# A change to a kernel

A Trainium2 kernel in raw Bass. Each change is traced through the code before it is run; then its result is given, and at the end why.

## The inputs

From the reference program:

~~~python
kernel_name = 'mk_seq_postln_d2_jaxref_r8_29ec37'
~~~

The reference program's inputs, by name, type and shape:

~~~text
L0_attn_resid_pre: float32 [8, 256, 128]
L0_attn_W_Q: float32 [16, 128, 64]
L0_attn_b_Q: float32 [16, 64]
L0_attn_W_K: float32 [16, 128, 64]
L0_attn_b_K: float32 [16, 64]
L0_attn_W_V: float32 [16, 128, 64]
L0_attn_b_V: float32 [16, 64]
L0_attn_W_O: float32 [16, 64, 128]
L0_attn_b_O: float32 [128]
L0_attn_ln1_w: float32 [128]
L0_attn_ln1_b: float32 [128]
L0_attn_ln2_w: float32 [128]
L0_attn_ln2_b: float32 [128]
L0_ffn_Wr: float32 [128, 16]
L0_ffn_br: float32 [16]
L0_ffn_W1: float32 [16, 128, 256]
L0_ffn_b1: float32 [16, 256]
L0_ffn_W2: float32 [16, 256, 128]
L0_ffn_b2: float32 [16, 128]
L1_attn_W1: float32 [1, 128]
L1_attn_b1: float32 [128]
L1_attn_W2: float32 [256, 128]
L1_ffn_wqkv: float32 [2, 128, 1536]
L1_ffn_q_scale: float32 [2, 64]
L1_ffn_k_scale: float32 [2, 64]
L1_ffn_wo: float32 [2, 512, 128]
L1_ffn_ln_g: float32 [2, 128]
L1_ffn_ln_b: float32 [2, 128]
L1_ffn_w1: float32 [2, 128, 682]
L1_ffn_b1: float32 [2, 682]
L1_ffn_w2: float32 [2, 341, 128]
L1_ffn_b2: float32 [2, 128]
~~~

## The kernel

This version passes the check below. Parts that the changes do not touch are left out, as marked.

~~~python
import concourse.bass as bass
from concourse import mybir
from contextlib import ExitStack
F32 = mybir.dt.float32
BF16 = mybir.dt.bfloat16
I32 = mybir.dt.int32
ALU = mybir.AluOpType
ACT = mybir.ActivationFunctionType
AX = mybir.AxisListType
P = 128
D = 128
B, S = 8, 256
TB = S // P
NT = B * TB
CH = 4
NC = NT // CH
EPS = 1e-5
H0, DH = 16, 64
PAIRS0 = H0 // 2
SLOTS = B * PAIRS0
# ... lines 21 to 26 stand in the diff
HID = 341
FCH = [(0, 128), (128, 128), (256, HID - 256)]
SCRATCH = 11264
NEG = -1e30
R_BQ, R_BK, R_BV, R_BO, R_LN1W, R_LN1B, R_CB1 = 0, 8, 16, 24, 25, 26, 27
R_B1, R_LV = 28, 60
LV = 8
FREE = 1
def build_program(nc, A, out):
    with ExitStack() as ctx:
        def sb(name, shape, dt=F32):
            return ctx.enter_context(nc.sbuf_tensor(name, shape, dt))
        def sem(name):
            return ctx.enter_context(nc.semaphore(name))
        psum = ctx.enter_context(nc.psum_tensor("psum", [P, 8, 512], F32))
        def bank(k):
            return psum[:, k, :]
        ident = sb("ident", [P, P])
        identb = sb("identb", [P, P], BF16)
        causal = sb("causal", [P, P])
        band0 = sb("band0", [P, 2, P], BF16)
        band1 = sb("band1", [P, 2, 192], BF16)
        shift = sb("shift", [P, P])
# ... lines 50 to 55 stand in the diff
        bo_all = sb("bo_all", [P, D])
        w_qkv0 = sb("w_qkv0", [P, PAIRS0, WCOLS])
        w_o0 = sb("w_o0", [P, PAIRS0, D])
        ln2w = sb("ln2w", [P, D])
        ln2b = sb("ln2b", [P, D])
        w_r = sb("w_r", [P, NE])
        br = sb("br", [P, NE])
        b2e = sb("b2e", [NE, D])
        w1c = sb("w1c", [P, D])
        w2c = sb("w2c", [P, 2, D])
        wqkv1 = sb("wqkv1", [P, 3 * INNER])
        wo1 = sb("wo1", [P, PAIRS1, D])
        wf1 = sb("wf1", [P, 2 * HID])
        wf2 = sb("wf2", [P, 3, D])
# ... lines 70 to 74 left out
        stream = sb("stream", [P, 3 * NT, D])
        x3 = stream[:, 0:NT, :]
        acc = stream[:, NT:2 * NT, :]
        x0 = stream[:, 2 * NT:3 * NT, :]
        x5 = x0
        big = sb("big", [P, SLOTS * S])
        zT = big[:, :].rearrange("p (g n) -> p g n", n=S)
        scratch = sb("scratch", [P, SCRATCH])
# ... lines 83 to 96 left out
        def from_big(*dims):
            return carve(0, dims)
        def from_scratch(*dims):
            return carve(1, dims)
        xT = sb("xT", [P, NT * P])
        comb = sb("comb", [P, NT, NE])
# ... lines 103 to 106 left out
        x_in = sem("x_in")
        w_in = sem("w_in")
        rows_zero = sem("rows_zero")
        rows_in = [sem(f"rows_in{i}") for i in range(2)]
        qkv_in, wo_in, bias_in = sem("qkv_in"), sem("wo_in"), sem("bias_in")
        const_ready = sem("const_ready")
        vec_ps = sem("vec_ps")
        vec_ready = sem("vec_ready")
        bo_ps = sem("bo_ps")
        phase_done = sem("phase_done")
# ... lines 117 to 123 left out
        a_var, a_rstd, a_xn, a_tr, a_xt = (sem(f"a_{n}") for n in ("var", "rstd", "xn", "tr", "xt"))
        xn = x3
        bv_wide = acc[:, 0:PAIRS0, :]
        bv_ready = sem("bv_ready")
        bo_ready = sem("bo_ready")
# ... lines 129 to 131 left out
        kZ = [from_scratch(2, S) for i in range(2)]
        vS = [from_scratch(TB, P) for i in range(2)]
        pr = [from_scratch(TB, 2, S) for i in range(2)]
        pt = [from_scratch(TB * S) for i in range(2)]
        mx = from_scratch(4)
# ... lines 137 to 142 stand in the diff
                                    "pt0", "pt1", "z", "zsb"))
        def score_bank(s, t):
            return bank(2 * s + t)
        def slot_live(g):
            return not isinstance(g, int) or 0 <= g < SLOTS
        def later(count):
            return not isinstance(count, int) or count > 0
        def run_slots(eng, slot):
            full = (2, SLOTS - 4)
            for g in range(-3, full[0]):
                slot(g, g % 2, g // 2)
            with eng.Fori(0, (full[1] - full[0]) // 2) as i:
                for s in range(2):
                    slot(i * 2 + (full[0] + s), s, i + full[0] // 2)
            for g in range(full[1], SLOTS):
                slot(g, g % 2, g // 2)
        at[1] = 0
        mid = [from_scratch(CH, D) for i in range(2)]
        uC = [from_scratch(CH, D) for i in range(2)]
        lg = from_scratch(NT, NE)
        ex = from_scratch(NT, NE)
        rmax = from_scratch(NT)
        rsum = from_scratch(NT)
        m8 = from_scratch(NT, 8)
        top2 = from_scratch(NT, 8)
# ... lines 168 to 183 stand in the diff
        x2 = [from_big(TB, D) for _ in range(4)]
        sqj = two(from_big, TB, D)
        ssq = two(from_big, TB)
        mq = two(from_big, TB)
        rn = two(from_big, TB)
        nrm = two(from_big, TB, D)
        xnT = [from_big(2 * S) for _ in range(4)]
        rel = two(from_big, TB * S)
        zb = two(from_big, S)
        az = two(from_big, S)
        sp = two(from_big, S)
        (e_var, e_rstd, e_x2, e_ssq, e_mq, e_rn, e_nrm, e_xnps, e_xn, e_sim, e_rel, e_ctr, e_zb, e_log, e_sp,
         e_o, e_y, e_yvar, e_yrstd, e_x3) = (sem(f"e_{n}") for n in (
# ... lines 197 to 204 left out
        v1 = two(from_big, TB, INNER)
        sq1 = two(from_big, INNER)
        t1 = two(from_big, INNER)
        t2 = two(from_big, INNER)
        qk = [two(from_big, 2 * INNER) for _ in range(2)]
        q1T = two(from_big, PAIRS1, S)
        k1Z = two(from_big, PAIRS1, 2, S)
# ... lines 212 to 231 left out
        (f_xc, f_xT, f_hT, f_qk, f_sq, f_rot, f_add, f_ss, f_rk, f_kn, f_rq, f_rq8, f_vps, f_v, f_tr, f_trs,
         f_s, f_nb, f_e, f_p, f_t, f_pt0, f_pt1, f_z, f_zsb, f_wo, f_xm, f_sh, f_var, f_rstd, f_hn,
         f_h2ps, f_h2, f_g, f_a, f_gl, f_hg, f_w2, f_x, f_zero, f_wqk, f_wv, f_wwo, f_wf1, f_wf2) = (
             sem(f"f_{n}") for n in (
# ... lines 236 to 238 left out
        layer_in = sem("layer_in")
        h_var, h_rstd, h_out = sem("h_var"), sem("h_rstd"), sem("h_out")
# ... lines 241 to 262 left out
        def run_steps(eng, step, after=None):
# ... lines 264 to 276 left out
        out_sem = sem("out_sem")
# ... lines 278 to 280 left out
        def _(sp_):
            sp_.dma_start(x0[:], A["L0_attn_resid_pre"].rearrange("b (t p) d -> p (b t) d", p=P)).then_inc(x_in, 16)
# ... lines 283 to 285 left out
            for r, name in ((R_BQ, "Q"), (R_BK, "K"), (R_BV, "V")):
                sp_.dma_start(vrows[0][r:r + PAIRS0, :], A[f"L0_attn_b_{name}"].rearrange("(a two) k -> a (two k)", two=2)
                              ).then_inc(rows_in[0], 16)
            for j, name in enumerate("QKV"):
                for h in range(2):
                    o = j * P + h * DH
                    sp_.dma_start(w_qkv0[:, :, o:o + DH],
                                  A[f"L0_attn_W_{name}"].rearrange("(a two) d k -> two d a k", two=2)[h]).then_inc(qkv_in, 16)
            sp_.dma_start(w_o0[:], A["L0_attn_W_O"].rearrange("h k d -> (h k) d").rearrange("(a p) d -> p a d", p=P)
                          ).then_inc(wo_in, 16)
            sp_.dma_start(bo_all[:], A["L0_attn_b_O"].partition_broadcast(P)).then_inc(bias_in, 16)
# ... lines 297 to 322 stand in the diff
            sp_.wait_ge(layer_in, 32)
            n_in = [32]
            def second(dst, src_):
                sp_.dma_start(dst, src_).then_inc(layer_in, 16)
                n_in[0] += 16
            for ready in (f_wqk, f_wv, f_wwo, f_wf1, f_wf2):
                sp_.sem_inc(ready, B)
# ... lines 330 to 333 left out
            sp_.sem_inc(f_wqk, B)
# ... lines 335 to 337 left out
            sp_.sem_inc(f_wv, B)
# ... lines 339 to 341 left out
            sp_.sem_inc(f_wwo, B)
            sp_.wait_ge(f_hg, B)
            second(lv[:], vec[:, R_LV + LV:R_LV + 2 * LV])
            layer1_load(second, 1, ("f1",))
            sp_.wait_ge(layer_in, n_in[0])
            sp_.sem_inc(f_wf1, B)
# ... lines 348 to 350 left out
            sp_.sem_inc(f_wf2, B)
# ... lines 352 to 357 left out
        def _(pool):
            pool.memset(mhalf[:], -0.5)
            pool.memset(onecol[:], 1.0)
            pool.memset(ident[:], 0.0)
# ... lines 362 to 367 left out
            pool.affine_select(out=ident[:], in_=ident[:], compare_op=ALU.not_equal, fill=1.0, base=0,
                               pattern=[[-1, P]], channel_multiplier=1)
            pool.affine_select(out=causal[:], in_=causal[:], compare_op=ALU.is_ge, fill=0.0, base=0,
                               pattern=[[-1, P]], channel_multiplier=1)
            pool.affine_select(out=band0[:], in_=band0[:], compare_op=ALU.is_ge, fill=NEG, base=0,
                               pattern=[[0, 2], [-1, P]], channel_multiplier=1)
            pool.affine_select(out=band1[:], in_=band1[:], compare_op=ALU.is_ge, fill=NEG, base=WIN,
                               pattern=[[0, 2], [-1, 192]], channel_multiplier=1)
            pool.affine_select(out=shift[:], in_=shift[:], compare_op=ALU.not_equal, fill=1.0, base=1,
                               pattern=[[-1, P]], channel_multiplier=1)
            pool.affine_select(out=carry[:], in_=carry[:], compare_op=ALU.not_equal, fill=1.0,
                               base=-(P - 1), pattern=[[-1, P]], channel_multiplier=1)
            pool.drain()
            pool.affine_select(out=band0[:], in_=band0[:], compare_op=ALU.is_ge, fill=NEG, base=WIN,
                               pattern=[[0, 2], [1, P]], channel_multiplier=-1)
# ... lines 383 to 388 stand in the diff
                pool.tensor_tensor(rstd[:, c, :], ve[:, c, :], mhalf[:, 0:CH], ALU.pow).then_inc(a_rstd, 1)
            end_phase(pool, 1)
            for s in range(2):
                pool.memset(kZ[s][64:P, 0, :], 0.0)
                pool.memset(kZ[s][0:64, 1, :], 0.0)
            pool.drain().then_inc(b_zero, 1)
            def rows(r, n, src, w=P):
                pool.dma_start(vrows[1][r:r + n, 0:w], src).then_inc(rows_in[1], 16)
            rows(R_B1, NE * KE, A["L0_ffn_b1"].rearrange("e (k p) -> (e k) p", p=P))
            for la in range(LAYERS):
                rows(R_LV + LV * la, 1, A["L1_ffn_ln_g"][la:la + 1, :])
                rows(R_LV + LV * la + 1, 1, A["L1_ffn_ln_b"][la:la + 1, :])
                for half in range(2):
                    for c, (o, w) in enumerate(FCH):
                        rows(R_LV + LV * la + 2 + 3 * half + c, 1,
                             A["L1_ffn_b1"][la:la + 1, half * HID + o:half * HID + o + w], w)
            def load(dst, src):
                pool.dma_start(dst, src).then_inc(w_in, 16)
            load(ln2w[:], A["L0_attn_ln2_w"].partition_broadcast(P))
            load(w_r[:], A["L0_ffn_Wr"])
            load(br[:], A["L0_ffn_br"].partition_broadcast(P))
            load(b2e[:], A["L0_ffn_b2"])
            load(w1c[:], A["L1_attn_W1"].rearrange("a d -> (a d)").partition_broadcast(P))
            load(w2c[:], A["L1_attn_W2"].rearrange("(a p) d -> p a d", p=P))
            load(tab[:], A["tables"].rearrange("j (t p) k -> p j t k", p=P))
            for j, name in enumerate(("q", "k")):
                load(qks[:, j], A[f"L1_ffn_{name}_scale"].rearrange("a b -> (a b)").partition_broadcast(P)
# ... lines 416 to 419 left out
            pool.tensor_tensor(x3, x0, bo_all[:].unsqueeze(1).to_broadcast([P, NT, D]), ALU.add)
            pool.drain()
            pool.tensor_tensor(x0, x0, ln2b[:].unsqueeze(1).to_broadcast([P, NT, D]), ALU.add)
            pool.drain().then_inc(c_x0, 1)
            end_phase(pool, 2)
            pool.memset(top2[:], -1.0)
# ... lines 426 to 429 left out
            for q in range(NC + 1):
                if q < NC:
                    pool.wait_ge(c_mid, q + 1)
                    pool.tensor_tensor(uC[q % 2], mid[q % 2], x0[:, q * CH:(q + 1) * CH, :], ALU.add).then_inc(c_u, 1)
                    pool.wait_ge(c_var, c_count(q, 0))
                    ln_rstd(q, 0)
# ... lines 436 to 445 stand in the diff
                pool.tensor_tensor(rstd[:, b % 2, 0:TB], ve[:, b % 2, 0:TB], mhalf[:, 0:TB], ALU.pow).then_inc(e_rstd, 1)
            def inverse_norm0(b):
                pool.wait_ge(e_mq, b + 1)
                pool.tensor_tensor(rn[b % 2][:], mq[b % 2][:], mhalf[:, 0:TB], ALU.pow).then_inc(e_rn, 1)
# ... lines 450 to 471 left out
            def copy_x(m):
# ... lines 473 to 476 left out
                pool.tensor_copy(xc[:], stream[:, bass.ds(m * TB, TB), :]).then_inc(f_xc, 1)
            def add_rot(m, s, i):
# ... lines 479 to 482 left out
                pool.tensor_tensor(qk[s][t][:, j * INNER:(j + 1) * INNER], t1[i % 2], t2[i % 2],
                                   ALU.add).then_inc(f_add, 1)
# ... lines 485 to 490 left out
            def scale_keys(m, s):
                pool.drain()
                for t in range(TB):
                    kk = qk[s][t][:, INNER:].rearrange("p (h k) -> p h k", h=H1)
                    last = pool.tensor_tensor(kk, kk, rqk[:, t, H1:].unsqueeze(2).to_broadcast([P, H1, DH]), ALU.mult)
                last.then_inc(f_kn, 1)
# ... lines 497 to 518 left out
        def _(act):
# ... lines 520 to 524 left out
            act.activation(bv_wide, vec[:, R_BV:R_BV + PAIRS0].unsqueeze(2).to_broadcast([P, PAIRS0, P]),
                           ACT.Copy).then_inc(bv_ready, 1)
# ... lines 527 to 531 left out
            act.wait_ge(b_zero, 2)
            def qk_out(g, s):
# ... lines 534 to 537 left out
                act.activation(kZ[s][0:64, 0, :], bank(6)[0:64, S:2 * S], ACT.Identity,
                               bias=wst[s][0:64, 3 * P + 1:3 * P + 2])
                act.activation(kZ[s][64:P, 1, :], bank(6)[64:P, S:2 * S], ACT.Identity,
                               bias=wst[s][64:P, 3 * P + 1:3 * P + 2]).then_inc(b_qksb, 1)
            def expo(g, s, t):
# ... lines 543 to 545 left out
                for h in range(2):
                    last = act.activation(pr[s][:, t, h, :], score_bank(s, t)[:, h * S:(h + 1) * S], ACT.Exp,
                                          bias=nb[s][:, 2 * t + h:2 * t + h + 1], scale=DH ** -0.5,
                                          accum_out=sm[s][:, 2 * t + h:2 * t + h + 1])
                last.then_inc(b_e, 1)
            def probs_out(g):
# ... lines 552 to 554 left out
                act.activation(pt[0][:], bank(4), ACT.Copy).then_inc(b_pt0, 1)
            def z_out(g):
                act.wait_ge(b_z, g + 1)
                apart(act)
                act.activation(zT[:, g, :], bank(4)[:, 0:S], ACT.Copy).then_inc(b_zsb, 1)
            def slot(g, s, h):
                if slot_live(g): probs_out(g)
                if slot_live(g + 1): expo(g + 1, 1 - s, 0)
                if slot_live(g + 1): expo(g + 1, 1 - s, 1)
                if slot_live(g): z_out(g)
                if slot_live(g + 3): qk_out(g + 3, 1 - s)
            run_slots(act, slot)
# ... lines 567 to 600 stand in the diff
                act.wait_ge(e_x2, b + 1)
                for t in range(TB):
                    last = act.activation(sqj[b % 2][:, t, :], x2[b % 4][:, t, :], ACT.Square,
                                          accum_out=ssq[b % 2][:, t:t + 1])
                last.then_inc(e_ssq, 1)
            def turned_out0(b):
# ... lines 607 to 609 left out
                act.activation(xnT[b % 4][:], bank(b % 2), ACT.Copy).then_inc(e_xn, 1)
# ... lines 611 to 613 left out
            def counter_out(b):
# ... lines 615 to 618 left out
                act.activation(z, bank(4 + b % 2)[:, 0:S], ACT.Identity, bias=vec[:, R_CB1:R_CB1 + 1])
# ... lines 620 to 624 left out
                act.activation(a, a, ACT.Ln, bias=onecol[:]).then_inc(e_log, 1)
# ... lines 626 to 633 left out
            def shift_in(m, s):
# ... lines 635 to 638 left out
                act.activation(hT[s][64:P, 1:S], bank(5)[64:P, 0:S - 1], ACT.Copy).then_inc(f_hT, 1)
# ... lines 640 to 644 left out
            def value_out(m, s, t):
# ... lines 646 to 648 left out
                act.activation(v1[s][:, t, :], bank(4 + t), ACT.Copy).then_inc(f_v, 1)
            def turned_out(m, s, u):
# ... lines 651 to 655 left out
                if u % 2:
                    act.activation(q1T[s][:, a:a + 2, :], src, ACT.Copy).then_inc(f_trs, 1)
                else:
                    act.activation(k1Z[s][0:64, a:a + 2, 0, :], src[0:64], ACT.Copy)
                    act.activation(k1Z[s][64:P, a:a + 2, 1, :], src[64:P], ACT.Copy).then_inc(f_trs, 1)
            def expo(m, s, a):
# ... lines 662 to 665 left out
                for t in range(TB):
                    for h in range(2):
# ... lines 668 to 671 left out
                        last = act.activation(o, src, ACT.Exp, bias=nb1[k][:, t, h:h + 1],
                                              scale=rq8[s][:, t, 2 * a + h:2 * a + h + 1],
                                              accum_out=sm1[k][:, t, h:h + 1])
                last.then_inc(f_e, 1)
            def probs_out(m, a):
                act.wait_ge(f_t, m * 4 + a + 1)
                act.activation(pt1[0][:], bank(2)[:, 0:3 * P], ACT.Copy).then_inc(f_pt0, 1)
            def z_out(m, s, a):
# ... lines 680 to 682 left out
                act.activation(oT1[s][:, a, :], bank(2)[:, 0:S], ACT.Copy).then_inc(f_zsb, 1)
            def normed_out(m):
                act.wait_ge(f_wf1, m + 1)
                act.wait_ge(f_h2ps, m + 1)
                act.activation(h2T[:], bank(6)[:, 0:S], ACT.Identity,
                               scale=lv[:, 0:1], bias=lv[:, 1:2]).then_inc(f_h2, 1)
            def gelus(m):
# ... lines 690 to 692 left out
                for c, (o, w) in enumerate(FCH):
                    last = act.activation(gl[0:w, c, :], hidden_bank(1, c), ACT.Gelu, bias=lv[0:w, 5 + c:6 + c])
                last.then_inc(f_gl, 1)
# ... lines 696 to 723 left out
        def _(pe):
            pe.wait_ge(const_ready, 1)
            pe.wait_ge(rows_in[0], 16 * N_ROWS[0])
            pe.transpose(bank(7)[:, 0:P], vrows[0][:], ident[:]).then_inc(vec_ps, 1)
# ... lines 728 to 739 left out
            pe.wait_ge(b_zero, 2)
            def project(g, s, turn):
                pe.wait_ge(staged[s], (turn + 1) * 32)
# ... lines 743 to 788 left out
            def attn_out0(c):
                if c >= 2:
                    pe.wait_ge(c_mid, c - 1)
                else:
                    pe.wait_ge((b_qksb, b_vsb)[c], SLOTS)
# ... lines 794 to 799 left out
                mm.then_inc(c_o, 1)
# ... lines 801 to 804 left out
            def turn_x1(c):
# ... lines 806 to 810 left out
                mm.then_inc(c_xtps, 1)
            pe.wait_ge(rows_in[1], 16 * N_ROWS[1])
            pe.transpose(bank(0)[:, 0:P], vrows[1][:], ident[:]).then_inc(vec_ps, 1)
# ... lines 814 to 816 left out
            def logits(c):
                pe.wait_ge(c_xt, c + 1)
                for t in range(c * CH, (c + 1) * CH):
                    mm = pe.matmul(bank(2)[:, t * NE:(t + 1) * NE], xT[:, t * P:(t + 1) * P], w_r[:],
# ... lines 821 to 827 left out
            def turn_comb(c):
                pe.wait_ge(c_comb, 1)
                if c:
                    pe.wait_ge(c_ct, c)
                for t in range(CH):
                    mm = pe.transpose(bank(6)[0:NE, t * P:(t + 1) * P], comb[:, c * CH + t, :], ident[:])
                mm.then_inc(c_ctps, 1)
            def bias_out(c):
                pe.wait_ge(c_ct, c + 1)
                if c:
                    pe.wait_ge(c_acc, c)
                for t in range(CH):
# ... lines 840 to 878 stand in the diff
                if b >= 2:
                    pe.wait_ge(e_xn, b - 1)
                for t in range(TB):
                    pe.transpose(bank(b % 2)[:, t * P:(t + 1) * P], x2[b % 4][:, t, :], ident[:])
                    mm = pe.transpose(bank(b % 2)[:, S + t * P:S + (t + 1) * P], nrm[b % 2][:, t, :], ident[:])
# ... lines 884 to 1074 left out
        def _(dve):
            def ln_stats(src, n, k, ready):
# ... lines 1077 to 1082 left out
                dve.tensor_scalar(ve[:, k, 0:n], mv[:, k, 0:n, 1], EPS, None, ALU.add).then_inc(ready, 1)
            def ln_apply(dst, src, n, k):
                for t in range(n):
                    last = dve.tensor_scalar(dst(t), src(t), mv[:, k, t, 0:1], rstd[:, k, t:t + 1],
                                             ALU.subtract, ALU.mult)
                return last
# ... lines 1089 to 1091 left out
            for c in range(NC + 1):
                if c < NC:
                    ln_stats(lambda t: x0[:, c * CH + t, :], CH, c, a_var)
                if c:
                    dve.wait_ge(a_rstd, c)
# ... lines 1097 to 1102 stand in the diff
            dve.wait_ge(bias_in, 32)
            dve.wait_ge(bo_ps, 1)
            dve.tensor_tensor(bo_all[:], bo_all[:], bank(5)[:, 0:D], ALU.add).then_inc(bo_ready, 1)
            mask = causal[:].unsqueeze(1).to_broadcast([P, 2, P])
            def neg_max(g, s):
                dve.wait_ge(b_s, g + 1)
                s0, s1 = (score_bank(s, t).rearrange("p (h n) -> p h n", h=2) for t in range(TB))
                dve.tensor_tensor(s0[:, :, 0:P], s0[:, :, 0:P], mask, ALU.mult)
                dve.tensor_tensor(s1[:, :, P:S], s1[:, :, P:S], mask, ALU.mult)
                dve.drain()
                dve.tensor_reduce(mx[:, 0:2], s0[:, :, 0:P], AX.X, ALU.max)
                dve.tensor_reduce(mx[:, 2:4], s1, AX.X, ALU.max)
                dve.drain()
                dve.tensor_scalar(nb[s][:, 0:2], mx[:, 0:2], -DH ** -0.5, 0.0, ALU.mult, ALU.min)
                dve.tensor_scalar(nb[s][:, 2:4], mx[:, 2:4], -DH ** -0.5, None, ALU.mult).then_inc(b_nb, 1)
            def normalise(g, s):
# ... lines 1119 to 1121 left out
                for t in range(TB):
                    for h in range(2):
                        last = dve.tensor_scalar(pr[s][:, t, h, :], pr[s][:, t, h, :], rs[:, 2 * t + h:2 * t + h + 1],
                                                 None, ALU.mult)
                last.then_inc(b_p, 1)
# ... lines 1127 to 1152 left out
            def mid_stats(c):
                dve.wait_ge(c_o, c + 1)
# ... lines 1155 to 1181 left out
            bc = lambda v: v.unsqueeze(2).to_broadcast([P, NT, NE])
            dve.wait_ge(c_top, 1)
            dve.wait_ge(c_lg, NC)
            dve.tensor_tensor(lg[:], bank(2)[:, 0:NT * NE].rearrange("p (t e) -> p t e", t=NT),
                              br[:].unsqueeze(1).to_broadcast([P, NT, NE]), ALU.add)
            dve.drain()
            dve.tensor_reduce(rmax[:], lg[:], AX.X, ALU.max)
            dve.drain()
            dve.tensor_tensor(lg[:], lg[:], bc(rmax[:]), ALU.subtract).then_inc(c_sub, 1)
            dve.wait_ge(c_exp, 1)
            dve.tensor_reduce(rsum[:], ex[:], AX.X, ALU.add)
            dve.drain()
            dve.reciprocal(rsum[:], rsum[:])
            dve.drain()
            dve.tensor_tensor(ex[:], ex[:], bc(rsum[:]), ALU.mult)
            dve.drain()
            for t in range(NT):
                dve.max(m8[:, t, :], ex[:, t, :])
            dve.drain()
            dve.tensor_copy(top2[:, :, 0:2], m8[:, :, 0:2])
            dve.tensor_tensor(rsum[:], m8[:, :, 0], m8[:, :, 1], ALU.add)
# ... lines 1203 to 1234 stand in the diff
            def normed(b):
                dve.wait_ge(e_rstd, b + 1)
                ln_apply(lambda t: x2[b % 4][:, t, :], lambda t: acc[:, b * TB + t, :], TB, b % 2).then_inc(e_x2, 1)
            def square_floor(b):
                dve.wait_ge(e_ssq, b + 1)
                dve.tensor_scalar(mq[b % 2][:], ssq[b % 2][:], 1e-12, None, ALU.max).then_inc(e_mq, 1)
            def unit_rows(b):
# ... lines 1242 to 1244 left out
                for t in range(TB):
                    last = dve.tensor_scalar(nrm[b % 2][:, t, :], x2[b % 4][:, t, :], rn[b % 2][:, t:t + 1], None, ALU.mult)
                last.then_inc(e_nrm, 1)
            def softplus(b):
# ... lines 1249 to 1251 left out
                dve.scalar_tensor_tensor(sp[b % 2][:], zb[b % 2][:], 0.0, az[b % 2][:], ALU.max, ALU.add).then_inc(e_sp, 1)
            def end_stats(b):
                y = x2[b % 4]
                dve.wait_ge(e_o, b + 1)
                dve.tensor_tensor(y[:], y[:], bank(6 + b % 2)[:, 0:S].rearrange("p (t d) -> p t d", t=TB), ALU.add)
# ... lines 1257 to 1272 left out
            dve.sem_inc(f_x, B)
            def rotate(m, i):
# ... lines 1275 to 1288 left out
                dve.tensor_tensor(o2[:, :, 32:64], src[:, :, 0:32], cb[:, :, 32:64], ALU.mult).then_inc(f_rot, 1)
# ... lines 1290 to 1293 left out
            def query_scales(m, s):
                dve.wait_ge(f_rq, m + 1)
                dve.tensor_scalar(rq8[s][:], rqk[:, :, 0:H1], 8.0, None, ALU.mult)
                dve.tensor_scalar(nrq8[s][:], rqk[:, :, 0:H1], -8.0, None, ALU.mult).then_inc(f_rq8, 1)
            def neg_max(m, s, a):
# ... lines 1299 to 1303 left out
                dve.tensor_tensor(nb1[k][:], mx1[k][:], nrq8[s][:, :, 2 * a:2 * a + 2], ALU.mult).then_inc(f_nb, 1)
            def normalise1(m, a):
# ... lines 1306 to 1309 left out
                for h in range(2):
                    dve.tensor_scalar(p0[k][:, h, :], p0[k][:, h, :], rs1[k][:, 0, h:h + 1], None, ALU.mult)
                    last = dve.tensor_scalar(p1[k][:, h, WIN:S], p1[k][:, h, WIN:S], rs1[k][:, 1, h:h + 1], None, ALU.mult)
                last.then_inc(f_p, 1)
# ... lines 1314 to 1316 left out
            def residual_mid(m, s):
                dve.wait_ge(f_wo, m + 1)
                dve.tensor_tensor(xm[s][:], stream[:, bass.ds(m * TB, TB), :],
                                  bank(6)[:, 0:S].rearrange("p (t d) -> p t d", t=TB), ALU.add).then_inc(f_xm, 1)
            def residual_out(m, s):
                dve.wait_ge(f_w2, m + 1)
                dve.tensor_tensor(stream[:, bass.ds(m * TB + NT, TB), :], xm[s][:],
                                  bank(7)[:, 0:S].rearrange("p (t d) -> p t d", t=TB), ALU.add).then_inc(f_x, 1)
# ... lines 1325 to 1331 left out
            def gate(m):
# ... lines 1333 to 1335 left out
                for c, (o, w) in enumerate(FCH):
                    last = dve.scalar_tensor_tensor(hg[0:w, c, :], hidden_bank(0, c), lv[0:w, 2 + c:3 + c],
                                                    gl[0:w, c, :], ALU.add, ALU.mult)
                last.then_inc(f_hg, 1)
# ... lines 1340 to 1380 left out
def rotary_tables():
# ... lines 1382 to 1386 left out
    base = ((half + np.float32(0.4 * DH)) / np.float32(1.4 * DH)).astype(np.float32)
# ... lines 1388 to 1394 left out
def kernel(**inputs):
# ... lines 1396 to 1399 left out
    arrays, A = {}, {}
    for name in _INS + ["tables"]:
        a = rotary_tables() if name == "tables" else np.ascontiguousarray(inputs[name])
        arrays[f"in_{name}"] = a
        A[name] = nc.dram_tensor(f"in_{name}", a.shape, mybir.dt.from_np(a.dtype), kind="ExternalInput").ap()
# ... lines 1405 to 1408 left out
~~~

## The check

Each version is built for the chip and then run in the instruction-level simulator with its race detector on. The run must end, and the outputs must be finite and agree with the reference within bounds. A version can fail by a data race, a semaphore race, a deadlock, NaN or inf, wrong values, a read of memory that it has not written, or a refusal by the build. The simulator fills memory that was never written with NaN and refuses most reads of bytes that still belong to an earlier tile.

## Change 1, to the kernel above

~~~diff
--- before.py
+++ after.py
@@ -21,6 +21,9 @@
 WCOLS = 3 * P + 2
 NE, HE = 16, 256
 KE = HE // P
+EROWS = NT * P
+TILES = 2 * NT + NE - 1
+WROW = HE + KE
 LAYERS, H1, WIN = 2, 8, 64
 INNER = H1 * DH
 PAIRS1 = H1 // 2
@@ -50,6 +53,11 @@
         carry = sb("carry", [P, P])
         mhalf = sb("mhalf", [P, TB * H1])
         onecol = sb("onecol", [P, 1])
+        lower = sb("lower", [P, P])
+        ones = sb("ones", [P, P])
+        ebase = sb("ebase", [P, NE])
+        within = sb("within", [P, NE, NT])
+        steps = sb("steps", [P, TILES])
         zrow = sb("zrow", [P, 1])
         vrows = [sb(f"vrows{i}", [P, P]) for i in range(2)]
         vec = sb("vec", [P, P])
@@ -137,6 +145,10 @@
         nb = [from_scratch(4) for i in range(2)]
         sm = [from_scratch(4) for i in range(2)]
         rs = from_scratch(4)
+        zfill = from_scratch(NE * EROWS * D // (SLOTS * P))
+        d_fill = sem("d_fill")
+        xd = nc.dram_tensor("routed_in", (NE * EROWS, D), F32, kind="Internal").ap()
+        xd_fill = xd.rearrange("(g p r) d -> p g (r d)", g=SLOTS, p=P)
         staged = [sem(f"b_staged{i}") for i in range(2)]
         (b_zero, b_qk, b_qksb, b_v, b_vsb, b_s, b_nb, b_e, b_p, b_t0, b_t1, b_pt0, b_pt1, b_z, b_zsb) = (
             sem(f"b_{n}") for n in ("zero", "qk", "qksb", "v", "vsb", "s", "nb", "e", "p", "t0", "t1",
@@ -168,16 +180,47 @@
         rest = from_scratch(NT, NE)
         combT = [from_scratch(CH * P)[0:NE] for i in range(2)]
         (c_x0, c_top, c_o, c_mid, c_u, c_var, c_rstd, c_x1, c_xtps, c_xt, c_lg, c_sub, c_exp, c_comb,
-         c_two, c_ctps, c_ct, c_yb, c_acc) = (sem(f"c_{n}") for n in (
+         c_ctps, c_ct, c_yb, c_acc) = (sem(f"c_{n}") for n in (
              "x0", "top", "o", "mid", "u", "var", "rstd", "x1", "xtps", "xt", "lg", "sub", "exp",
-             "comb", "two", "ctps", "ct", "yb", "acc"))
+             "comb", "ctps", "ct", "yb", "acc"))
         at[0] = 0
-        w1e = [sb(f"w1e{i}", [P, HE]) for i in range(2)]
-        w2e = [sb(f"w2e{i}", [P, KE, D]) for i in range(2)]
-        gE = [from_scratch(KE, CH * P) for i in range(2)]
-        b1x = [from_scratch(KE) for i in range(2)]
-        we_in = [sem(f"we_in{i}") for i in range(2)]
-        u_ready, g_ready, y_ready, acc_done = (sem(n) for n in ("u_ready", "g_ready", "y_ready", "acc_done"))
+        w1all = from_big(NE, WROW)
+        w2all = from_big(NE, KE, D)
+        got = [[from_big(D) for t in range(NT)] for k in range(2)]
+        sel = from_scratch(NT, NE)
+        hi = from_scratch(NT, NE)
+        incl = from_scratch(NE, NT)
+        pos = from_scratch(NT, NE)
+        slotf = from_scratch(2, NT)
+        wgt = from_scratch(2, NT)
+        ncnt = from_scratch(NE)
+        nlive = from_scratch(NE, NT)
+        nt_e = from_scratch(NE)
+        cum = from_scratch(NE)
+        past = from_scratch(TILES, NE)
+        tile_e = from_scratch(TILES)
+        tile_c = from_scratch(TILES)
+        tile_j = from_scratch(TILES)
+        sloti = sb("sloti", [P, 2, NT], I32)
+        backi = sb("backi", [P, 2, NT], I32)
+        back = from_scratch(NT, NE)
+        backf = from_scratch(2, NT)
+        shiftc = from_scratch(NE)
+        tile_ei = sb("tile_ei", [1, TILES], I32)
+        tile_row = sb("tile_row", [1, TILES], I32)
+        xtile = [from_scratch(D) for i in range(4)]
+        xtT = [from_scratch(P) for i in range(2)]
+        w1s = [from_scratch(WROW) for i in range(2)]
+        gE = [from_scratch(KE, P) for i in range(2)]
+        otile = [from_scratch(D) for i in range(4)]
+        base = x0
+        od = nc.dram_tensor("routed_out", (TILES * P, D), F32, kind="Internal").ap()
+        x_tile = [sem(f"x_tile{i}") for i in range(4)]
+        o_tile = [sem(f"o_tile{i}") for i in range(4)]
+        (d_w, d_b1, d_sel, d_rank, d_pos, d_sent, d_map, d_tr, d_xT, d_up, d_g, d_down, d_out, d_back) = (
+            sem(f"d_{n}") for n in ("w", "b1", "sel", "rank", "pos", "sent", "map", "tr", "xT", "up", "g",
+                                    "down", "out", "back"))
+        got_in = [sem(f"got{c}") for c in range(NC)]
         at[0] = 0
         def two(make, *dims):
             return [make(*dims) for _ in range(2)]
@@ -297,26 +340,40 @@
             sp_.dma_start(ln2b[:], A["L0_attn_ln2_b"].partition_broadcast(P)).then_inc(bias_in, 16)
             sp_.wait_ge(phase_done, 4)
             sp_.wait_ge(qkv_in, 6 * 16)
+            sp_.wait_ge(b_zero, 2)
             def stage(b, a, g, s):
                 if later(g - 1):
                     sp_.wait_ge(b_v, g - 1)
                     sp_.wait_ge(b_qksb, g - 1)
                 sp_.dma_start(wst[s][:], w_qkv0[:, a, :]).then_inc(staged[s], 16)
                 sp_.dma_start(xst[s][:], xT[:, bass.ds(b * S, S)]).then_inc(staged[s], 16)
+                sp_.dma_start(xd_fill[:, bass.ds(g, 1), :].rearrange("p a n -> p (a n)"), zfill).then_inc(d_fill, 16)
             for a in range(PAIRS0):
                 stage(0, a, a, a % 2)
             with sp_.Fori(1, B) as b:
                 with sp_.Fori(0, PAIRS0 // 2) as pp:
                     for s in range(2):
                         stage(b, pp * 2 + s, b * PAIRS0 + pp * 2 + s, s)
-            for e in range(2):
-                sp_.dma_start(w1e[e][:], A["L0_ffn_W1"][e]).then_inc(we_in[e], 16)
-                sp_.dma_start(w2e[e][:], A["L0_ffn_W2"][e].rearrange("(k p) d -> p k d", p=P)).then_inc(we_in[e], 16)
-            with sp_.Fori(1, NE // 2) as i:
-                for e in range(2):
-                    sp_.wait_ge(y_ready, i * (2 * NC) + ((e - 1) * NC + 2))
-                    sp_.dma_start(w1e[e][:], A["L0_ffn_W1"][i * 2 + e]).then_inc(we_in[e], 16)
-                    sp_.dma_start(w2e[e][:], A["L0_ffn_W2"][i * 2 + e].rearrange("(k p) d -> p k d", p=P)).then_inc(we_in[e], 16)
+            sp_.wait_ge(c_o, NC)
+            sp_.dma_start(w1all[:, :, 0:HE], A["L0_ffn_W1"].rearrange("e d h -> d e h")).then_inc(d_w, 16)
+            for k in range(KE):
+                sp_.dma_start(w2all[:, :, k, :], A["L0_ffn_W2"].rearrange("e (k p) d -> k p e d", p=P)[k]
+                              ).then_inc(d_w, 16)
+            sp_.wait_ge(d_map, 1)
+            sp_.wait_ge(d_sent, 2 * NT * 16)
+            def fetch(j):
+                if j >= 4:
+                    sp_.wait_ge(d_tr, j - 3)
+                row = sp_.value_load(tile_row[0:1, j:j + 1], min_val=0, max_val=NE * EROWS - P)
+                sp_.dma_start(xtile[j % 4], xd[bass.ds(row, P), :]).then_inc(x_tile[j % 4], 16)
+            def put(j):
+                sp_.wait_ge(d_out, j + 1)
+                sp_.dma_start(od[j * P:(j + 1) * P, :], otile[j % 4]).then_inc(o_tile[j % 4], 16)
+            for j in range(TILES + 4):
+                if j < TILES:
+                    fetch(j)
+                if j >= 4:
+                    put(j - 4)
             sp_.wait_ge(phase_done, 16)
             sp_.dma_start(lv[:], vec[:, R_LV:R_LV + LV]).then_inc(layer_in, 16)
             sp_.dma_start(rotc[:], rot[:, 0]).then_inc(layer_in, 16)
@@ -383,6 +440,15 @@
             pool.affine_select(out=band1[:], in_=band1[:], compare_op=ALU.is_ge, fill=NEG, base=0,
                                pattern=[[0, 2], [1, 192]], channel_multiplier=-1)
             pool.tensor_copy(identb[:], ident[:])
+            pool.memset(lower[:], 1.0)
+            pool.memset(ones[:], 1.0)
+            pool.memset(within[:], 1.0)
+            pool.iota(ebase[:], [[EROWS, NE]], base=0, channel_multiplier=0, allow_small_or_imprecise_dtypes=True)
+            pool.iota(steps[:], [[1, TILES]], base=0, channel_multiplier=0, allow_small_or_imprecise_dtypes=True)
+            pool.drain()
+            pool.memset(within[:, :, 0], 0.0)
+            pool.affine_select(out=lower[:], in_=lower[:], compare_op=ALU.is_ge, fill=0.0, base=-1,
+                               pattern=[[1, P]], channel_multiplier=-1)
             pool.drain().then_inc(const_ready, 1)
             for c in range(NC):
                 pool.wait_ge(a_var, c + 1)
@@ -436,10 +502,20 @@
                 if q >= 1:
                     pool.wait_ge(c_var, c_count(q - 1, 1))
                     ln_rstd(q - 1, 1)
-            for c in range(NC):
-                y = acc[:, c * CH:(c + 1) * CH, :]
-                pool.wait_ge(c_xtps, c + 1)
-                pool.tensor_tensor(y, y, y, ALU.add).then_inc(c_two, 1)
+            pool.wait_ge(d_pos, 1)
+            pool.wait_ge(d_fill, SLOTS * 16)
+            for t in range(NT):
+                for k in range(2):
+                    pool.indirect_dma_start(out=xd, out_offset=bass.IndirectOffsetOnAxis(ap=sloti[:, k, t:t + 1], axis=0),
+                                            in_=acc[:, t, :], in_offset=None).then_inc(d_sent, 16)
+            pool.wait_ge(d_back, 1)
+            for i in range(4):
+                pool.wait_ge(o_tile[i], 16 * len(range(i, TILES, 4)))
+            for t in range(NT):
+                for k in range(2):
+                    pool.indirect_dma_start(out=got[k][t], out_offset=None, in_=od,
+                                            in_offset=bass.IndirectOffsetOnAxis(ap=backi[:, k, t:t + 1], axis=0)
+                                            ).then_inc(got_in[t // CH], 16)
             end_phase(pool, 3)
             def norm_rstd(b):
                 pool.wait_ge(e_var, b + 1)
@@ -567,34 +643,40 @@
             end_phase(act, 2)
             act.wait_ge(vec_ps, 2)
             act.activation(vec[:, R_B1:P], bank(0)[:, R_B1:P], ACT.Copy).then_inc(vec_ready, 1)
-            act.sem_inc(g_ready, 2)
+            act.drain()
+            act.wait_ge(c_o, NC)
+            act.activation(w1all[:, :, HE:WROW], vec[:, R_B1:R_B1 + NE * KE].rearrange("p (e k) -> p e k", k=KE),
+                           ACT.Copy).then_inc(d_b1, 1)
             for c in range(NC):
                 act.wait_ge(c_xtps, c + 1)
                 act.activation(xT[:, c * CH * P:(c + 1) * CH * P], bank(4 + c % 2), ACT.Copy).then_inc(c_xt, 1)
             act.wait_ge(c_sub, 1)
             act.activation(ex[:], lg[:], ACT.Exp).then_inc(c_exp, 1)
-            def gelu(n, u, e):
-                if u % NC == 0:
-                    act.activation(b1x[u // NC], vec[:, bass.ds(e * KE + R_B1, KE)], ACT.Copy)
-                    act.drain()
-                act.wait_ge(u_ready, n + 1)
-                act.wait_ge(y_ready, n + 1)
-                for kt in range(KE):
-                    last = act.activation(gE[u % 2][:, kt, :], bank(2 * (u % 2) + kt), ACT.Gelu,
-                                          bias=b1x[u // NC][:, kt:kt + 1])
-                last.then_inc(g_ready, 1)
             def comb_out(c):
                 act.wait_ge(c_ctps, c + 1)
                 if c >= 2:
                     act.wait_ge(c_yb, c - 1)
                 act.activation(combT[c % 2], bank(6)[0:NE, :], ACT.Copy).then_inc(c_ct, 1)
-            with act.Fori(0, NE // 2 - 1) as i:
-                for u in range(2 * NC):
-                    gelu(i * 2 * NC + u, u, i * 2 + u // NC)
-            for u in range(2 * NC):
-                gelu((NE // 2 - 1) * 2 * NC + u, u, NE - 2 + u // NC)
-                if u < NC:
-                    comb_out(u)
+            for c in range(NC):
+                comb_out(c)
+            def gelu(j):
+                act.wait_ge(d_up, j + 1)
+                if j >= 2:
+                    act.wait_ge(d_down, j - 1)
+                for kt in range(KE):
+                    last = act.activation(gE[j % 2][:, kt, :], bank(2 + j % 2)[:, kt * P:(kt + 1) * P], ACT.Gelu,
+                                          bias=w1s[j % 2][:, HE + kt:HE + kt + 1])
+                last.then_inc(d_g, 1)
+            def out_tile(j):
+                act.wait_ge(d_down, j + 1)
+                if j >= 4:
+                    act.wait_ge(o_tile[j % 4], 16 * (j // 4))
+                act.activation(otile[j % 4], bank(4 + j % 2)[:, 0:D], ACT.Copy).then_inc(d_out, 1)
+            for j in range(TILES + 1):
+                if j < TILES:
+                    gelu(j)
+                if j >= 1:
+                    out_tile(j - 1)
             end_phase(act, 3)
             act.preload_act_table_set("natural_log_exp_and_others")
             def squares(b):
@@ -840,39 +922,49 @@
                     mm = pe.matmul(bank(7)[:, t * P:(t + 1) * P], combT[c % 2][:, t * P:(t + 1) * P],
                                    b2e[:], start=True, stop=True)
                 mm.then_inc(c_yb, 1)
-            pe.sem_inc(y_ready, 2)
-            def up(n, u, turn):
-                if u % NC == 0:
-                    pe.wait_ge(we_in[u // NC % 2], (turn + 1) * 32)
-                pe.wait_ge(g_ready, n + 1)
+            pe.wait_ge(d_sel, 1)
+            flat = sel.rearrange("p t e -> p (t e)")
+            pe.matmul(bank(0)[:, 0:NT * NE], lower[:], flat, start=True, stop=True)
+            pe.matmul(bank(1)[:, 0:NT * NE].rearrange("p (e t) -> p e t", t=NT), ones[:],
+                      sel.rearrange("p t e -> p e t"), start=True, stop=True).then_inc(d_rank, 1)
+            for c in range(NC + 1):
+                if c < NC:
+                    turn_comb(c)
+                if c >= 1:
+                    bias_out(c - 1)
+            def turn_tile(j):
+                pe.wait_ge(x_tile[j % 4], 16 * (j // 4 + 1))
+                if j >= 2:
+                    pe.wait_ge(d_xT, j - 1)
+                pe.transpose(bank(j % 2)[:, 0:P], xtile[j % 4], ident[:]).then_inc(d_tr, 1)
+            def up(j):
+                pe.wait_ge(d_xT, j + 1)
+                if j >= 2:
+                    pe.wait_ge(d_g, j - 1)
                 for kt in range(KE):
-                    mm = pe.matmul(bank(2 * (u % 2) + kt), w1e[u // NC % 2][:, kt * P:(kt + 1) * P],
-                                   xT[:, (u % NC) * CH * P:(u % NC + 1) * CH * P], start=True, stop=True)
-                mm.then_inc(u_ready, 1)
-            def down(n, u):
-                pe.wait_ge(g_ready, n + 1 + 2)
-                pe.wait_ge(acc_done, n + 1)
-                for t in range(CH):
-                    for kt in range(KE):
-                        mm = pe.matmul(bank(4 + u % 2)[:, t * P:(t + 1) * P], gE[u % 2][:, kt, t * P:(t + 1) * P],
-                                       w2e[u // NC][:, kt, :], start=(kt == 0), stop=(kt == KE - 1))
-                mm.then_inc(y_ready, 1)
-            pe.wait_ge(vec_ready, 1)
-            up(0, 0, 0)
-            pe.wait_ge(c_comb, 1)
-            with pe.Fori(0, NE // 2 - 1) as i:
-                for u in range(2 * NC):
-                    up(i * 2 * NC + u + 1, u + 1, i + (u + 1) // (2 * NC))
-                    down(i * 2 * NC + u, u)
-            for u in range(2 * NC):
-                n = (NE // 2 - 1) * 2 * NC + u
-                if u + 1 < 2 * NC:
-                    up(n + 1, u + 1, NE // 2 - 1)
-                down(n, u)
-                if u < NC:
-                    turn_comb(u)
-                if 1 <= u <= NC:
-                    bias_out(u - 1)
+                    mm = pe.matmul(bank(2 + j % 2)[:, kt * P:(kt + 1) * P], w1s[j % 2][:, kt * P:(kt + 1) * P],
+                                   xtT[j % 2], start=True, stop=True)
+                mm.then_inc(d_up, 1)
+            def down(j):
+                e = pe.value_load(tile_ei[0:1, j:j + 1], min_val=0, max_val=NE - 1)
+                pe.wait_ge(d_g, j + 1)
+                if j >= 2:
+                    pe.wait_ge(d_out, j - 1)
+                for kt in range(KE):
+                    mm = pe.matmul(bank(4 + j % 2)[:, 0:D], gE[j % 2][:, kt, :], w2all[:, bass.ds(e, 1), kt, :],
+                                   start=(kt == 0), stop=(kt == KE - 1))
+                mm.then_inc(d_down, 1)
+            pe.wait_ge(d_map, 1)
+            pe.wait_ge(d_w, 3 * 16)
+            turn_tile(0)
+            turn_tile(1)
+            up(0)
+            for j in range(TILES):
+                if j + 2 < TILES:
+                    turn_tile(j + 2)
+                if j + 1 < TILES:
+                    up(j + 1)
+                down(j)
             end_phase(pe, 3)
             def turn0(b):
                 pe.wait_ge(e_nrm, b + 1)
@@ -1097,6 +1189,7 @@
                     ln_apply(lambda t: xn[:, (c - 1) * CH + t, :], lambda t: x0[:, (c - 1) * CH + t, :], CH,
                              c - 1).then_inc(a_xn, 1)
             end_phase(dve, 1)
+            dve.memset(zfill, 0.0)
             for s in range(2):
                 dve.memset(score_bank(s, 0).rearrange("p (h n) -> p h n", h=2)[:, :, P:S], 0.0)
             dve.drain().then_inc(b_zero, 1)
@@ -1203,32 +1296,114 @@
             dve.drain()
             dve.tensor_scalar(rsum[:], rsum[:], 1e-9, None, ALU.max)
             for t in range(NT):
-                dve.match_replace(rest[:, t, :], top2[:, t, :], ex[:, t, :], 0.0)
+                dve.match_replace(rest[:, t, :], top2[:, t, :], ex[:, t, :], -1.0)
             dve.drain()
             dve.reciprocal(rsum[:], rsum[:])
-            dve.tensor_tensor(rest[:], ex[:], rest[:], ALU.subtract)
-            dve.drain()
-            dve.tensor_tensor(comb[:], rest[:], bc(rsum[:]), ALU.mult).then_inc(c_comb, 1)
-            dve.sem_inc(acc_done, 2)
-            dve.wait_ge(c_two, NC)
-            def add_expert(n, u, e):
-                dve.wait_ge(y_ready, n + 1 + 2)
-                for t in range(CH):
-                    tt = (u % NC) * CH + t
-                    dve.scalar_tensor_tensor(acc[:, tt, :], bank(4 + u % 2)[:, t * P:(t + 1) * P],
-                                             comb[:, tt, e], acc[:, tt, :], ALU.mult, ALU.add)
-                dve.drain().then_inc(acc_done, 1)
-            with dve.Fori(0, NE // 2 - 1) as i:
-                for u in range(2 * NC):
-                    add_expert(i * 2 * NC + u, u, bass.ds(i * 2 + u // NC, 1))
-            for u in range(2 * NC):
-                e = NE - 2 + u // NC
-                add_expert((NE // 2 - 1) * 2 * NC + u, u, slice(e, e + 1))
-                if 1 <= u <= NC:
-                    y = acc[:, (u - 1) * CH:u * CH, :].rearrange("p t d -> p (t d)")
-                    dve.wait_ge(c_yb, u)
-                    dve.tensor_tensor(y, y, bank(7), ALU.add).then_inc(c_acc, 1)
-                    dve.drain()
+            dve.tensor_scalar(sel[:], rest[:], 0.0, None, ALU.is_lt)
+            dve.drain().then_inc(d_sel, 1)
+            dve.tensor_tensor(rest[:], ex[:], sel[:], ALU.mult)
+            dve.drain()
+            dve.tensor_tensor(comb[:], rest[:], bc(rsum[:]), ALU.mult)
+            dve.drain().then_inc(c_comb, 1)
+            dve.wait_ge(d_rank, 1)
+            total = bank(1)[:, 0:NT * NE].rearrange("p (e t) -> p e t", t=NT)
+            dve.tensor_tensor_scan(incl.rearrange("p e t -> p (e t)"), within[:].rearrange("p e t -> p (e t)"),
+                                   bank(1)[:, 0:NT * NE], 0.0, ALU.mult, ALU.add)
+            dve.drain()
+            dve.tensor_copy(ncnt, incl[:, :, NT - 1])
+            dve.tensor_tensor(pos, incl.rearrange("p e t -> p t e"), total.rearrange("p e t -> p t e"), ALU.subtract)
+            dve.drain()
+            dve.tensor_tensor(pos, pos, bank(0)[:, 0:NT * NE].rearrange("p (t e) -> p t e", e=NE), ALU.add)
+            dve.drain()
+            dve.tensor_tensor(pos, pos, ebase[:].unsqueeze(1).to_broadcast([P, NT, NE]), ALU.add)
+            dve.drain()
+            dve.tensor_tensor(pos, pos, sel, ALU.mult)
+            dve.drain()
+            dve.tensor_reduce(slotf[:, 0, :], pos, AX.X, ALU.max)
+            dve.tensor_reduce(slotf[:, 1, :], pos, AX.X, ALU.add)
+            dve.drain()
+            dve.tensor_tensor(slotf[:, 1, :], slotf[:, 1, :], slotf[:, 0, :], ALU.subtract)
+            dve.drain()
+            dve.tensor_copy(sloti[:], slotf)
+            dve.drain().then_inc(d_pos, 1)
+            dve.tensor_scalar(nlive, ebase[:].rearrange("p (a t) -> p a t", a=1).to_broadcast([P, NE, NT]),
+                              float(P) / EROWS, None, ALU.mult)
+            dve.drain()
+            dve.tensor_tensor(nlive, ncnt.unsqueeze(2).to_broadcast([P, NE, NT]), nlive, ALU.is_gt)
+            dve.drain()
+            dve.tensor_reduce(nt_e, nlive, AX.X, ALU.add)
+            dve.drain()
+            dve.tensor_tensor_scan(cum, ones[:, 0:NE], nt_e, 0.0, ALU.mult, ALU.add)
+            dve.drain()
+            dve.tensor_scalar(tile_j[0:1, :], cum[0:1, NE - 1:NE].to_broadcast([1, TILES]), -1.0, None, ALU.add)
+            dve.drain()
+            dve.tensor_tensor(tile_j[0:1, :], tile_j[0:1, :], steps[0:1, :], ALU.min)
+            dve.drain()
+            c1 = cum[0:1, :].unsqueeze(1).to_broadcast([1, TILES, NE])
+            dve.tensor_tensor(past[0:1], c1, tile_j[0:1, :].unsqueeze(2).to_broadcast([1, TILES, NE]), ALU.is_le)
+            dve.drain()
+            dve.tensor_reduce(tile_e[0:1, :], past[0:1], AX.X, ALU.add)
+            dve.drain()
+            dve.tensor_tensor(past[0:1], past[0:1], c1, ALU.mult)
+            dve.drain()
+            dve.tensor_reduce(tile_c[0:1, :], past[0:1], AX.X, ALU.max)
+            dve.drain()
+            dve.tensor_tensor(tile_c[0:1, :], tile_j[0:1, :], tile_c[0:1, :], ALU.subtract)
+            dve.drain()
+            dve.scalar_tensor_tensor(tile_c[0:1, :], tile_e[0:1, :], float(NT), tile_c[0:1, :], ALU.mult, ALU.add)
+            dve.drain()
+            dve.tensor_scalar(tile_c[0:1, :], tile_c[0:1, :], float(P), None, ALU.mult)
+            dve.tensor_copy(tile_ei[:], tile_e[0:1, :])
+            dve.drain()
+            dve.tensor_copy(tile_row[:], tile_c[0:1, :])
+            dve.drain().then_inc(d_map, 1)
+            dve.tensor_tensor(shiftc, cum, nt_e, ALU.subtract)
+            dve.drain()
+            dve.scalar_tensor_tensor(shiftc, shiftc, float(P), ebase[:], ALU.mult, ALU.subtract)
+            dve.drain()
+            dve.tensor_tensor(back, pos, shiftc.unsqueeze(1).to_broadcast([P, NT, NE]), ALU.add)
+            dve.drain()
+            dve.tensor_tensor(back, back, sel, ALU.mult)
+            dve.drain()
+            dve.tensor_reduce(backf[:, 0, :], back, AX.X, ALU.max)
+            dve.tensor_reduce(backf[:, 1, :], back, AX.X, ALU.add)
+            dve.drain()
+            dve.tensor_tensor(backf[:, 1, :], backf[:, 1, :], backf[:, 0, :], ALU.subtract)
+            dve.drain()
+            dve.tensor_copy(backi[:], backf)
+            dve.drain().then_inc(d_back, 1)
+            dve.tensor_tensor(hi, pos, slotf[:, 0, :].unsqueeze(2).to_broadcast([P, NT, NE]), ALU.is_equal)
+            dve.drain()
+            dve.tensor_tensor(hi, hi, comb[:], ALU.mult)
+            dve.drain()
+            dve.tensor_reduce(wgt[:, 0, :], hi, AX.X, ALU.add)
+            dve.drain()
+            dve.tensor_tensor(hi, comb[:], hi, ALU.subtract)
+            dve.drain()
+            dve.tensor_reduce(wgt[:, 1, :], hi, AX.X, ALU.add)
+            for c in range(NC):
+                dve.wait_ge(c_yb, c + 1)
+                dve.scalar_tensor_tensor(base[:, c * CH:(c + 1) * CH, :].rearrange("p t d -> p (t d)"),
+                                         acc[:, c * CH:(c + 1) * CH, :].rearrange("p t d -> p (t d)"), 2.0, bank(7),
+                                         ALU.mult, ALU.add).then_inc(c_acc, 1)
+            dve.wait_ge(d_b1, 1)
+            dve.wait_ge(d_w, 3 * 16)
+            def take_tile(j):
+                e = dve.value_load(tile_ei[0:1, j:j + 1], min_val=0, max_val=NE - 1)
+                if j >= 2:
+                    dve.wait_ge(d_g, j - 1)
+                dve.tensor_copy(w1s[j % 2], w1all[:, bass.ds(e, 1), :].rearrange("p a n -> p (a n)"))
+                dve.wait_ge(d_tr, j + 1)
+                if j >= 2:
+                    dve.wait_ge(d_up, j - 1)
+                dve.tensor_copy(xtT[j % 2], bank(j % 2)[:, 0:P]).then_inc(d_xT, 1)
+            for j in range(TILES):
+                take_tile(j)
+            for t in range(NT):
+                dve.wait_ge(got_in[t // CH], CH * 2 * 16)
+                dve.scalar_tensor_tensor(acc[:, t, :], got[0][t], wgt[:, 0, t:t + 1], base[:, t, :], ALU.mult, ALU.add)
+                dve.drain()
+                dve.scalar_tensor_tensor(acc[:, t, :], got[1][t], wgt[:, 1, t:t + 1], acc[:, t, :], ALU.mult, ALU.add)
             end_phase(dve, 3)
             def norm_stats(b):
                 ln_stats(lambda t: acc[:, b * TB + t, :], TB, b % 2, e_var)
~~~

### Trace

1. Hunks in order.
 - Constants: EROWS=2048, TILES=47, WROW=258.
 - SBUF: `lower`, `ones`, `ebase`, `within`, `steps`.
 - Attention scratch: `zfill`, DRAM `routed_in`, semaphore `d_fill`.
 - Expert scratch and `big`: routing arrays, `w1all`, `w2all`, `got`, tile buffers, DRAM `routed_out`, `d_*`, `x_tile`, `o_tile`, `got_in`. `w1e`, `w2e`, `we_in`, `u_ready`, `g_ready`, `y_ready`, `acc_done` and `c_two` go.
 - SP: a fill DMA per slot, whole-weight loads, fetch/put per tile.
 - Pool: constants, 32 scatters, 32 gathers.
 - ACT: biases into `w1all`, gelu and output copy per tile.
 - PE: rank matmuls in banks 0 and 1, then transpose, up and down in banks 0-5.
 - DVE: `zfill` memset, routing arithmetic, tile copies, weighted sum.

2. Space. `zfill` is 16*2048*128/(64*128)=512 words. In `big`, 16*258+16*256+32*128=12320 of 16384 words. In scratch, the names from `mid` to `combT` take 4128 words, routing 2589 and tile buffers 2308, so 9025 of 11264. The named SBUF tensors add under 3 KiB and removing `w1e`/`w2e` frees 4 KiB. Space closes.

3. Fill contents. `xd_fill` has g=64, p=128, r=4, so each slot writes 512 words per partition and 64 slots cover 32768 rows. `dve.memset(zfill, 0.0)` precedes the DVE drain that increments `b_zero`, and SP has `wait_ge(b_zero, 2)`. Scatters follow `pool.wait_ge(d_fill, SLOTS * 16)`. Unrouted rows read as zero, so NaN from `xd` closes.

4. Routing arithmetic. `lower` keeps 1 where i-k-1>=0, a strict prefix. `within` is 0 at t=0, so the scan restarts per expert, and `incl` minus the total gives earlier tiles' count. `match_replace` writes -1 at the two picks; probabilities are not negative, so `is_lt 0` selects exactly those. The larger position belongs to the larger expert and is at least 2048, so `is_equal` picks one entry. `nlive` compares the count with 0,128,..., giving the ceiling. Total tiles are at most 32+15=47. Repeats past the end are clamped by `min` with cum-1. Rows are (e*16+j-c)*128, within bounds. Values close.

5. PSUM operands. The scan takes `within` from SBUF and bank 1; the `pos` operations take at most one PSUM input each. The Trainium skill's PSUM page limits a VectorE instruction to one PSUM tensor input; this holds. Bank 0 is rewritten by `turn_tile(0)` only after `d_map`, later than the DVE reads. The two `up` matmuls sharing a bank both start, but clearing touches bits, not data, and neither accumulates afterwards. Closed.

6. Tile pipeline. At j=0 PE has turned tiles 0,1 and raised `up(0)`; then turn 2, up 1, down 0. `fetch(4)` waits `d_tr` 1. `put(0)` follows `fetch(4)` and waits `d_out` 1. At j=20 `fetch` waits `d_tr` 17, while PE turns two ahead of `down`; `put(16)` needs only tiles up to about 18, already fetched. `out_tile(4)` waits `o_tile[0]`>=16, supplied by `put(0)`. The last `put(46)` comes at j=50. `w1s[j%2]` is rewritten after `d_g` j-1, which covers both up and gelu. No cycle here.

7. Combine chain. `bias_out(c)` waits `c_acc` c, DVE waits `c_yb` c+1, ACT runs `comb_out` before the gelus. DVE reaches the `base` loop without needing tiles. Closed. The new `act.wait_ge(c_o, NC)` before the first `c_xt` could matter if PE interleaves `attn_out0` with `logits`; that order is in omitted lines and is not judged.

8. Final sum. DVE rewrites `acc` after `got_in`; that follows `o_tile`, fetches, and SP's `wait_ge(d_sent, 2 * NT * 16)`, so the scatters' reads of `acc` are over. `wgt[:, 1, :]` has no drain after it, but the `c_acc` to `c_yb` exchange with PE stands between. Closed.

9. Who holds `zfill` until the fills end? The DMAs read it in slots 0 to 63; slot 63 is issued once `b_v` and `b_qksb` reach 62. `d_fill` reports their completion, and its only wait is Pool's, placed after `pool.wait_ge(d_pos, 1)`. The staging DMAs waited on by PE are issued before the same slot's fill. The Trainium skill's DMA page says DMAs on one queue complete without order, and only the full semaphore count shows landing.

10. Which bytes does phase 3 put there? `at[1] = 0` restarts the scratch. From `kZ` to `rs` there are 1024+512+2048+1024+4+8+8+4=4632 words, so `zfill` is 4632..5144 plus whatever lines 129 to 131 carve. With nothing carved there, it overlaps `hi`, `incl` (4640..4896) and `pos` (4896..5152). If those lines carve the weight and activation staging and a query buffer (2*386+2*256+2*256=1796), `zfill` is 6428..6940, over `back` (6413..6669), `backf`, `shiftc` and `xtile`.

11. Is any writer of these ordered after the fill? `xtile` is, through `d_sent` behind Pool's `d_fill` wait. DVE's are not: `incl` and `pos` are written before `d_pos`, and `shiftc`, `back` and `backf` follow `d_map` with no wait on `d_fill`, `d_sent` or anything after Pool's wait. `dve.wait_ge(d_w, 48)` comes later. DVE thus writes bytes that an unfinished fill may be reading. In time the last fill probably ended long before, but no increment says so, and the race detector works on order. Only an offset of about 2085 or more hidden words would leave `xtile` and later buffers alone under `zfill`.

12. Forecast. The leading fault is the unordered pair of the last `zfill` DMA read and DVE's writes of reused scratch (`incl`/`pos` or `shiftc`/`back`). It rests on the missing `d_fill` wait at the phase change. The exact offset depends on omitted carves, and the ACT wait on `c_o` stays a smaller, unseen risk of deadlock. A data race is expected.

Verdict before the run: it fails with a data race (chance of passing: 35 in 100).

### Result

The version failed with a data race.

~~~text
RaceCondition: Single-core race (core 0)
WRITE(scratch) without proper synchronization with prior op READ(scratch) that updates d_fill to 1024, but this WRITE only waited on d_fill >= 1008. The prior op is SDMA packets on HWDGE queue of SP (qSPDynamicHW) engines 0,1,2,3,4,5,6,7,8,9,10,11,12,13,14,15 (#206 on engine 0).
Prior Instruction I-165 :  SP DMACopy out=[dt.float32@routed_in_set:R[SP_tmp_163][[512, 128], [1, 512]], R64[SP_bcreg1_lo:SP_bcreg1_hi]] in=[dt.float32@scratch_set+6428:[[11264, 128], [1, 512]], R64[SP_bcreg1_lo:SP_bcreg1_hi]] queue=qSPDynamicHW mode=Copy oob_is_err=True cce_op=AluOpType.bypass single_packet=False ant_dge_precooked=True  update:S[d_fill]+=16
Current Instruction I-7362 : DVE TensorTensor out=[dt.float32@scratch_set+6701:[[11264, 128], [1, 16]]] in=[dt.float32@scratch_set+5504:[[11264, 128], [1, 16]], dt.float32@scratch_set+5488:[[11264, 128], [1, 16]]] op=AluOpType.subtract 
~~~

## Trying a fix

Step 11 found it. `scratch_set+6428`, 512 words, is `zfill`, read by the last fill; the DVE write at 6701 is `shiftc`. `d_fill` at 1024 covers that read, so DVE needs this wait itself; placed before the scan, it also protects `back` and `backf`.

~~~diff
--- before.py
+++ after.py
@@ -1307,4 +1307,5 @@
             dve.drain().then_inc(c_comb, 1)
             dve.wait_ge(d_rank, 1)
+            dve.wait_ge(d_fill, SLOTS * 16)
             total = bank(1)[:, 0:NT * NE].rearrange("p (e t) -> p e t", t=NT)
             dve.tensor_tensor_scan(incl.rearrange("p e t -> p (e t)"), within[:].rearrange("p e t -> p (e t)"),
~~~

All 64 fills must land before DVE writes `incl` or anything later in the routing scratch, so `shiftc`, `back` and `backf` are ordered behind the reads of `zfill`. The fills were issued in the attention phase and need nothing from this part of DVE, so no cycle arises. `xtile` is already ordered through `d_sent`. The remaining risk is a later fault in the tile pipeline, the indirect gathers or the final sum that this stop concealed. Chance of passing: 80 in 100.

The patched version passed the check.

The run confirms that a DVE wait on the full `d_fill` count removes the race and that no later fault was hidden behind it; the patched version was not run on a chip. The patch cures the fault. It gives up overlap between unfinished fills and the routing arithmetic from the scan on. The code shows a later place, directly before the write of `shiftc`, which no run tested. DVE need not wait on `d_fill` itself, as the try said: a wait on a signal that Pool raises after its own `d_fill` wait would give the same order.

## Why change 1 failed

Bytes that a new phase reuses need an ordering from their last reader to each engine that writes them. The read of a fill is known to be over when all of that DMA's increments have arrived, or when a later DMA whose writes follow the read in the same rings is known to have landed. The last fill had no such later DMA ordered before `shiftc`, and Pool's wait for the full count passed nothing to DVE before `shiftc`. Fills before the last are ordered, likely because slot 63's staging writes follow their reads in the same rings and PE waits on those.

Before the change, SP's slot DMAs in the attention phase were only the staging ones, whose `staged` counts PE waits for before the phase ends.

On a chip the read is equally unordered; the DMA page says only the full count shows completion. Output harm does not follow: scatters wait for all fills and overwrite routed rows, and `backi` gathers only routed rows, so stray finite values would stay in padding rows. A corrupted fill was not run.

The trace in hindsight. Steps 9 to 11 decided it and hold: the unshared `d_fill` wait, the overlap after `at[1] = 0`, and the unordered `shiftc` writer. Step 10 offered two offsets because lines 129 to 131 are left out; its guess of 1796 hidden words gives 4632+1796=6428, the message's offset, so `incl` and `pos` are not hit and `back`, `backf` and `shiftc` are. The message refines step 11: 63 of the 64 fills count as ordered before DVE. The doubt of steps 7 and 12, a deadlock from `act.wait_ge(c_o, NC)`, is settled for the simulator, since the patched version keeps that wait and passed. Step 3's sentence that unrouted rows read as zero relied on every fill reading an untouched `zfill`, which the race leaves unordered for the last fill. The other closed steps agree with that pass.

To carry over. When a change adds a DMA that reads a buffer carved from a region reused by the next phase, add up the carves and check that each engine or DMA writing the overlap is ordered after every such read. A wait for the DMA's full completion count gives that order, directly or through a signal raised after it, and so does a wait for a later DMA whose writes follow the read in the same rings. A wait on some other engine that passes nothing on does not.
